# A change to a kernel

A Trainium2 kernel in raw Bass. Each change is traced through the code before it is run; then its result is given, and at the end why.

## The inputs

The reference program's inputs, by name, type and shape:

~~~text
L0_attn_hidden_states: float32 [8, 256, 128]
L0_attn_in_proj_w: float32 [512, 128]
L0_attn_conv_w: float32 [256, 32, 4]
L0_attn_conv_b: float32 [256]
L0_attn_ln_g: float32 [256]
L0_attn_ln_b: float32 [256]
L0_attn_fc_w: float32 [128, 256]
L0_attn_fc_b: float32 [128]
L0_attn_cproj_w: float32 [256, 128]
L0_attn_cproj_b: float32 [256]
L0_attn_out_w: float32 [128, 256]
L0_ffn_gate_w: float32 [8, 128]
L0_ffn_w1: float32 [8, 128, 352]
L0_ffn_w2: float32 [8, 352, 128]
L0_ffn_w3: float32 [8, 128, 352]
L1_attn_Wqkv: float32 [128, 384]
L1_attn_bqkv: float32 [384]
L1_attn_Wout: float32 [128, 128]
L1_attn_bout: float32 [128]
L1_attn_omega: float32 [8, 32]
L1_ffn_w1_w: float32 [512, 128]
L1_ffn_w1_s: float32 [512]
L1_ffn_w2_w: float32 [512, 128]
L1_ffn_w2_s: float32 [512]
L1_ffn_h1_w: float32 [512, 512]
L1_ffn_h1_s: float32 [512]
L1_ffn_h2_w: float32 [512, 512]
L1_ffn_h2_s: float32 [512]
L1_ffn_w3_w: float32 [128, 512]
L1_ffn_w3_s: float32 [128]
~~~

## The kernel

This version passes the check below. Parts that the changes do not touch are left out, as marked.

~~~python
import numpy as np
import concourse.bass as bass
from concourse import mybir
from contextlib import ExitStack
P = 128
BATCHES, SEQ, D = 8, 256, 128
TOKENS = BATCHES * SEQ
TILES = SEQ // P
INNER, TAPS, GROUPS = 256, 4, 8
PAD = TAPS - 1
EXPERTS, TOP_K, HIDDEN = 8, 2, 352
HIDDEN_TILES = -(-HIDDEN // P)
SLOT_TILES = TOKENS * TOP_K // P + EXPERTS - 1
# ... lines 14 to 28 left out
REGION = TOKENS + P
ROWS = EXPERTS * REGION + DUMMY_TILES * P
HEADS, FEATS = 16, 32
HEAD_DIM = D // HEADS
GROUP_HEADS = P // FEATS
HEAD_GROUPS = HEADS // GROUP_HEADS
FF = 512
FF_TILES = FF // P
ATTENTION_STEPS, MLP_LAG = 12, 3
EARLY = 2
FLY = 3
# ... lines 40 to 48 left out
C_IDENT, C_BEFORE, C_KVMASK = 0, P, 2 * P
# ... lines 50 to 59 left out
def steps(engine, count, lag, step, ahead=0, first=0, left=0):
# ... lines 61 to 66 left out
def attention(step, first=0, end=ATTENTION_STEPS):
    for s in range(first, end):
        step(s)
def alone(engine, carrier):
    engine.sem_inc(carrier, 1)
def live(n, count):
    return not isinstance(n, int) or 0 <= n < count
def wait(engine, semaphore, value):
    if not isinstance(value, int) or value > 0:
        engine.wait_ge(semaphore, value)
def build(nc, A, out):
    fp32, f32r, bf16 = mybir.dt.float32, mybir.dt.float32r, mybir.dt.bfloat16
    u32, i32 = mybir.dt.uint32, mybir.dt.int32
    ALU, ACT, AX = mybir.AluOpType, mybir.ActivationFunctionType, mybir.AxisListType
    ctx = ExitStack()
    with ctx:
        def sb(name, shape, dt=fp32):
            return ctx.enter_context(nc.sbuf_tensor("sb_" + name, shape, dt))
        def sems(prefix, names):
            return {n: ctx.enter_context(nc.semaphore(f"{prefix}_{n}")) for n in names.split()}
# ... lines 87 to 89 left out
        ident = const[:, C_IDENT:C_IDENT + P]
# ... lines 91 to 102 left out
        w2 = sb("w2", [P, EXPERTS, HIDDEN_TILES, D])
        qk_w = sb("qk_w", [P, 2, P])
# ... lines 105 to 111 stand in the diff
        ff_s = sb("ff_s", [P, 4, FF_TILES])
        ff_out_s = sb("ff_out_s", [P, D])
# ... lines 114 to 117 left out
        before = sb("before", [P, P], bf16)
        ones_bf = sb("ones_bf", [P, P], bf16)
        ones = sb("ones", [P, FEATS])
# ... lines 121 to 129 left out
        mid_out = sb("mid_out", [P, D])
        w13_hi = sb("w13_hi", [P, EXPERTS, 2 * HIDDEN], f32r)
# ... lines 132 to 138 stand in the diff
        xT_hi, xT_lo = sb("xT_hi", [P, 2, PAD + SEQ], f32r), sb("xT_lo", [P, 2, PAD + SEQ], f32r)
        touched = sb("touched", [P, 1])
# ... lines 141 to 147 left out
        res = sb("res", [P, TILES * D])
        x1T = sb("x1T", [P, SEQ])
        stats = sb("stats", [P, TILES, 6])
        mv = sb("mv", [P, TILES, 2])
        veps = sb("veps", [P, TILES])
        rstd = sb("rstd", [P, TILES])
# ... lines 154 to 157 left out
        stats_h = sb("stats_h", [P, TILES, 6])
        mv_h = sb("mv_h", [P, TILES, 2])
        veps_h = sb("veps_h", [P, TILES])
        rstd_hs = sb("rstd_hs", [P, 2, TILES])
        rstd_h = rstd_hs[:, 0, :]
# ... lines 163 to 170 left out
        earlier = sb("earlier", [P, TILES, EXPERTS], bf16)
# ... lines 172 to 201 left out
        hid_room, hidT_room, act1_room, rows_in, f_res, ff_out = (stage[:, a:b] for a, b in zip(starts, starts[1:]))
# ... lines 203 to 208 left out
        hid, hidT = (r.rearrange("p (j f) -> p j f", j=FLY) for r in (hid_room, hidT_room))
# ... lines 210 to 213 left out
        x_kept = rows_by_k[:, :, :, 0, 0:D]
        kv_turned = hT[:, 0, 0, :]
        kvT = hT[:, 0, 1, 0:P].rearrange("p (g c) -> p g c", c=FEATS)
        sum1 = work[:, 0, 0:SEQ].rearrange("p (t d) -> p t d", d=D)
        res2_of = (res, work[:, 0, SEQ:])
        v_rooms = room(xT_in)[:, :, SEQ:].rearrange("p (n t) (g c) -> p n t g c", t=TILES, c=2 * FEATS)
        own_column = v_rooms[:, 0, 0, :, FEATS:]
        x2T = work[:, 1, SEQ:]
# ... lines 222 to 228 stand in the diff
        x3T_hi, x3T_lo = (over(w, 0, BATCHES, SEQ) for w in (w13_hi, w13_lo))
        a_hi, a_lo = (over(w, TOKENS, FF_TILES, SEQ) for w in (w13_hi, w13_lo))
# ... lines 231 to 237 stand in the diff
        f_last = room(xT_in)[:, :, 0:SEQ]
        f_out = work[:, 2, 0:TILES * D]
        odd = sb("odd", [P, 2 * FF_TILES + 1])
        odd_any = sb("odd_any", [P, 2 * FF_TILES + 1])
        odd_i = sb("odd_i", [FEATS, 1], i32)
# ... lines 243 to 250 stand in the diff
            return ps[:, bank + m % 2, m // 2 * SEQ:(m // 2 + 1) * SEQ]
        def second_bank(b, m):
            return ps[:, 4 + (m + 2) % 4, 0:SEQ] if isinstance(b, int) and b == 0 else half_bank(4, m)
        ld = sems("ld", "const bias front x_first x conv w13_a w13_b w2 att ff ff_h0 ff_h1")
        wt = sems("wt", "before memset hid_zero conv_mm front_hi front_lo fc_g conv_b3 cproj_bb small_mm small out_b3 zero_rows moe_hi moe_lo att_hi att_lo ff_hi ff_lo fi_hi fi_lo ff_out odd_any odd_mm odd_i")
        g0 = sems("g0", "x_hi x_lo front gate h mv rstd pre tr pre_tr hT fc mid out res"
# ... lines 257 to 259 left out
        carrier = sems("carrier", "dve pool")
        tb = sems("tb", "ends step ready rest")
        mo = sems("mo", "tr hi lo up act1 hid hid_tr hidT down out stored_ahead")
# ... lines 263 to 269 stand in the diff
        block = ctx.enter_context(nc.Block())
        def loaded(engine, table, first, count, most):
            return nc.values_load_multi_w_load_instructions(table[0:1, bass.ds(first, count)], engines=(engine,),
                                                            min_val=0, max_val=most, skip_runtime_bounds_check_because="the table is built within these bounds")[1]
        @block.sync
        def _(sp):
# ... lines 276 to 282 left out
            for half, sem in enumerate((ld["w13_a"], ld["w13_b"])):
                part = slice(half * EXPERTS // 2, (half + 1) * EXPERTS // 2)
                sp.dma_start(w13[:, part, :], A["w13"][:, part, :]).then_inc(sem, 16)
# ... lines 286 to 289 left out
            for tile, src in ((qk_b, "qk_b"), (wv, "wv"), (bv, "bv"), (wout, "wout"), (bout, "bout")):
# ... lines 291 to 304 left out
            def pads(first, count):
                end = loaded(mybir.EngineType.SP, ends, first, count, EXPERTS * REGION)
# ... lines 307 to 354 left out
        def _(pool):
# ... lines 356 to 393 left out
            def route_step(i):
# ... lines 395 to 398 left out
                if i == 6:
                    pool.wait_ge(wt["moe_lo"], EXPERTS)
                    pool.memset(hid[:, :, :], 0.0).then_inc(wt["hid_zero"], 1)
# ... lines 402 to 410 left out
            def split_qk(i):
                if i == 0:
                    pool.wait_ge(ld["att"], 16 * 7)
                    nc.gpsimd.tensor_copy(qk_hi[:, :, :], qk_w[:, :, :]).then_inc(wt["att_hi"], 1)
# ... lines 415 to 426 stand in the diff
                    nc.gpsimd.tensor_copy(fi_hi, ff_in).then_inc(wt["fi_hi"], 1)
                else:
                    pool.wait_ge(wt["fi_hi"], 1)
                    nc.gpsimd.tensor_tensor(fi_lo, ff_in, fi_hi.bitcast(fp32), ALU.subtract).then_inc(wt["fi_lo"], 1)
# ... lines 431 to 433 left out
            def split_bout(n):
                less = [const[:, C_SPLIT + k:C_SPLIT + k + 1] for k in range(3)]
                part, rest = b_part[:, 0:D], b_rest[:, 0:D]
# ... lines 437 to 439 left out
                elif n in (1, 4):
                    nc.gpsimd.tensor_scalar(part, bout3[:, :], less[n // 4], None, ALU.mult).then_inc(at["bout3"], 1)
                elif n in (2, 5):
                    nc.gpsimd.tensor_tensor(rest, bout[:, :] if n == 2 else rest, part, ALU.subtract).then_inc(at["bout3"], 1)
# ... lines 444 to 446 left out
                    nc.gpsimd.tensor_scalar(bout3[:, :], rest, less[2], None, ALU.mult).then_inc(at["bout3"], 1)
            def prepare(n):
# ... lines 449 to 455 stand in the diff
                    scaled_out()
                elif n < 14:
                    split_bout(n - 7)
            def store_answers(t):
                pool.wait_ge(mo["out"], t + 1 + max(0, 4 - t // 2))
                wait(pool, mo_out[t % FLY], 16 * ((t - AHEAD) // FLY))
                alone(pool, carrier["pool"])
                nc.gpsimd.indirect_dma_start(
                    answers[:, :], bass.IndirectOffsetOnAxis(ap=routed_row(t)[:, AT_DEST:AT_DEST + 1].bitcast(u32), axis=0),
                    routed_row(t)[:, 0:D], None).then_inc(mo["stored_ahead"] if t < AHEAD else mo_out[t % FLY], 16)
            def answers_sum(b):
                if live(b, BATCHES):
# ... lines 468 to 484 stand in the diff
            def x3_root(b):
                if live(b, BATCHES):
# ... lines 487 to 497 stand in the diff
                b = i - 3
                if live(b, BATCHES):
                    inverse_root(ff["mv"], ff["rstd"], b + 1, mv, veps, rstd, TILES)
                if live(i, BATCHES):
                    for m in range(FF_TILES // 2 if isinstance(i, int) and i in (1, BATCHES - 1) else FF_TILES):
                        pool.wait_ge(ff["a_hi"], FF_TILES * i + m + 1)
                        nc.gpsimd.tensor_tensor(a_lo[:, m, :], f_a[:, m, :], a_hi[:, m, :].bitcast(fp32), ALU.subtract).then_inc(ff["a_lo"], 1)
            for t in range(31):
                store_answers(t)
                if t >= AHEAD - 1:
                    prepare(t - AHEAD + 1)
# ... lines 509 to 516 stand in the diff
                x2_root(1)
# ... lines 518 to 523 stand in the diff
                for c in range(GROUP_HEADS):
# ... lines 525 to 541 stand in the diff
            mlp_rest(1)
            steps(pool, BATCHES, MLP_LAG, mlp_rest, ahead=1, first=EARLY)
        @block.scalar
        def _(act):
            act.dma_start(w_gate[:, :], A["w_gate"]).then_inc(ld["front"], 16)
            act.dma_start(const[:, :], A["const"]).then_inc(ld["const"], 16)
            act.dma_start(conv_b[:, :], A["conv_b"]).then_inc(ld["bias"], 16)
# ... lines 549 to 552 left out
            nc.scalar.activation(front_hi[:, TAPS, :], w_gate[:, :], ACT.Copy).then_inc(wt["front_hi"], 1)
            for t in range(2):
                act.wait_ge(wt["conv_mm"], t + 1)
                nc.scalar.activation(front_hi[:, 0:TAPS, t * P:(t + 1) * P],
                                     ps[:, t, :].rearrange("p (k o) -> p k o", o=P), ACT.Copy).then_inc(wt["front_hi"], 1)
            def high_part(b):
# ... lines 559 to 561 left out
                nc.scalar.activation(xT_hi[:, b % 2, :], xT_in[:, b, :], ACT.Copy).then_inc(g0["x_hi"], 1)
# ... lines 563 to 643 left out
            def expert_step(t):
# ... lines 645 to 647 left out
                if t in SPLIT_AT:
                    r = SPLIT_AT.index(t)
                    act.wait_ge(ld["ff_h0"] if r < FF_TILES else ld["ff_h1"], 16)
                    nc.scalar.activation(fh_hi[:, r, :], ff_h[r // FF_TILES][:, r % FF_TILES, :], ACT.Copy).then_inc(wt["ff_hi"], 1)
            for t in range(6, 39):
                expert_step(t)
# ... lines 654 to 699 stand in the diff
                    act.wait_ge(wt["ff_lo"], 2 * FF_TILES)
                    act.wait_ge(at["res"], BATCHES)
                    act.wait_ge(at["x2"], BATCHES)
                    act.wait_ge(at["lo"], BATCHES)
                    act.wait_ge(at["v_tok"], BATCHES)
# ... lines 705 to 740 left out
            biased_and_squared(0, 1)
            key_exps(0)
# ... lines 743 to 751 stand in the diff
            mlp_first(1, (2,))
# ... lines 753 to 767 left out
        def _(dve):
            V = nc.vector
            def by_tile(rows):
                return rows.rearrange("p (t d) -> p t d", d=D)
            def split(hi, lo, src, sem_hi, sem_lo, n):
# ... lines 773 to 785 left out
            def moments(src, stats_, mv_, tiles, width, sem, n):
                row_sums(src, stats_, tiles, width, sem)
                row_moments(stats_, mv_, tiles, sem, n)
            def normalise(dst, src, mv_, rstd_, tiles, width, sem):
                for t in range(tiles):
                    cols = slice(t * width, (t + 1) * width)
# ... lines 792 to 794 left out
            def normalise_rows(b, src, mv_, rstd_, sem):
                for t in range(TILES):
                    last = V.scalar_tensor_tensor(x_kept[:, b, t, :], src[:, t * D:(t + 1) * D], mv_[:, t, 0:1],
                                                  rstd_[:, t:t + 1].to_broadcast([P, D]), ALU.subtract, ALU.mult)
                last.then_inc(sem, 1)
            V.memset(earlier[:, :, :], 0.0).then_inc(wt["before"], 1)
            dve.wait_ge(ld["const"], 16)
            V.tensor_copy(before[:, :], const[:, C_BEFORE:C_BEFORE + P]).then_inc(wt["before"], 1)
# ... lines 803 to 811 left out
            V.tensor_copy(first_rows[:, :], const[:, C_ROW:C_ROW + max(PHASE_TILES)]).then_inc(wt["before"], 1)
# ... lines 813 to 983 left out
            def place(b):
# ... lines 985 to 1034 left out
            def scaled_product(b):
# ... lines 1036 to 1038 left out
                for t in range(TILES):
                    cols = slice(t * D, (t + 1) * D)
# ... lines 1041 to 1047 left out
                V.tensor_tensor(res_of[b % 2][:, 0:SEQ], ps[:, 7, 0:SEQ], x_in[:, b, :], ALU.add).then_inc(g0["res"], 1)
# ... lines 1049 to 1156 left out
            def expert_step(t):
# ... lines 1158 to 1160 left out
                if t - 1 in SPLIT_AT:
                    r = SPLIT_AT.index(t - 1)
                    dve.wait_ge(wt["ff_hi"], r + 1)
                    V.tensor_tensor(fh_lo[:, r, :], ff_h[r // FF_TILES][:, r % FF_TILES, :], fh_hi[:, r, :].bitcast(fp32),
                                    ALU.subtract).then_inc(wt["ff_lo"], 1)
# ... lines 1166 to 1174 left out
            def odd_weights():
                dve.wait_ge(wt["odd_any"], 2 * FF_TILES + 1)
                V.tensor_scalar(odd_any[:, :], odd[:, :], 0.0, None, ALU.not_equal).then_inc(wt["odd_any"], 1)
# ... lines 1178 to 1196 stand in the diff
                    moments(res2_of[b % 2], stats_of[b % 2], mv_of[b % 2], TILES, D, at["mv"], b + 1)
            def x2_norm(b):
                if live(b, BATCHES):
                    dve.wait_ge(at["rstd"], 2 * b + 2)
                    normalise_rows(b, res2_of[b % 2], mv_of[b % 2], rstd_of[b % 2], at["x2"])
            def biased_v(b):
                if live(b, BATCHES):
                    if b == 0:
                        dve.wait_ge(at["ones"], 2)
                    dve.wait_ge(at["v_mm"], b + 1)
                    wait(dve, at["kv_mm"], b - 1)
                    by_group = "p (t g c) -> p t g c"
                    for t in range(TILES):
                        last = V.tensor_tensor(v_rooms[:, b % 2, t, :, 0:FEATS],
                                               ps[:, 2, t * D:(t + 1) * D].rearrange("p (g c) -> p g c", c=FEATS),
                                               bv[:, :].rearrange("p (g c) -> p g c", c=FEATS), ALU.add)
                    last.then_inc(at["v_tok"], 1)
            def own_sums(b):
# ... lines 1215 to 1221 stand in the diff
                                    own.unsqueeze(2).to_broadcast([P, HEAD_GROUPS, GROUP_HEADS, HEAD_DIM]),
                                    const[:, C_KVMASK:C_KVMASK + FEATS].rearrange("p (h d) -> p h d", d=HEAD_DIM).unsqueeze(1).to_broadcast(
                                        [P, HEAD_GROUPS, GROUP_HEADS, HEAD_DIM]), ALU.mult).then_inc(at["kv"], 1)
# ... lines 1225 to 1234 left out
            def x3_residual(b):
                if live(b, BATCHES):
# ... lines 1237 to 1271 stand in the diff
                        n = FF_TILES * i + m
                        dve.wait_ge(ff["silu"], n + 1)
                        wait(dve, ff["a_lo"], FF_TILES * i if isinstance(i, int) and i == 2 else n - FF_TILES + 1)
                        V.scalar_tensor_tensor(f_a[:, m, :], ps[:, first_bank(i, m), SEQ:], ff_s[:, 1, m:m + 1],
                                               f_silu[:, m, :], ALU.mult, ALU.mult).then_inc(ff["act"], 1)
            def shared_low_parts(b):
                for m in range(FF_TILES // 2, FF_TILES):
                    dve.wait_ge(ff["a_hi"], FF_TILES * b + m + 1)
                    V.tensor_tensor(a_lo[:, m, :], f_a[:, m, :], a_hi[:, m, :].bitcast(fp32), ALU.subtract).then_inc(ff["a_lo"], 1)
            def mlp_rest(i):
                b = i - 3
                if live(b, BATCHES):
# ... lines 1284 to 1286 left out
                    V.tensor_tensor(by_tile(f_res), out_rows, x_kept[:, b, :, :], ALU.add).then_inc(ff["res"], 1)
                    dve.wait_ge(ff["res"], b + 1)
                    moments(f_res, stats, mv, TILES, D, ff["mv"], b + 1)
                    dve.wait_ge(ff["rstd"], 2 * b + 2)
# ... lines 1291 to 1296 left out
            def low_parts_of_second(b, tiles=range(FF_TILES)):
                for m in tiles:
                    if live(b, BATCHES):
# ... lines 1300 to 1303 left out
                        hi, lo = g_rooms(b)
# ... lines 1305 to 1315 left out
                        V.tensor_copy(a_hi[:, m, :], f_a[:, m, :]).then_inc(ff["a_hi"], 1)
            def mlp_step(i):
# ... lines 1318 to 1348 stand in the diff
            mlp_first(0, (0, 1))
            x3_residual(7)
            mlp_first(0, (2, 3))
            parts_of_first(0)
# ... lines 1353 to 1369 left out
        def _(pe):
            mm, transpose = nc.tensor.matmul, nc.tensor.transpose
            def mm3(dst, lhs, rhs, start, stop):
                mm(dst, lhs[0], rhs[0], start=start, stop=False)
                mm(dst, lhs[0], rhs[1], start=False, stop=False)
                return mm(dst, lhs[1], rhs[0], start=False, stop=stop)
# ... lines 1376 to 1397 left out
            def front(b, t, part):
# ... lines 1399 to 1403 left out
                def x_at(tap):
                    cols = slice(t * P + tap, t * P + tap + P)
# ... lines 1406 to 1419 left out
            def transposes(b):
                pe.wait_ge(g0["h"], b + 1)
                wait(pe, g0["hT"], b)
                for t in range(TILES):
                    for k in range(2):
                        cols = slice((2 * t + k) * P, (2 * t + k + 1) * P)
# ... lines 1426 to 1514 left out
            def up_products(u):
                if live(u, SLOT_TILES):
# ... lines 1517 to 1525 left out
                    for w in range(2):
                        cols = slice(w * HIDDEN, (w + 1) * HIDDEN)
# ... lines 1528 to 1579 left out
                down_product(t - 4)
            for t in range(6, 39):
                expert_step(t)
            def odd_weights():
                pe.wait_ge(wt["odd_any"], 2 * FF_TILES + 2)
                pe.wait_ge(mo["lo"], SLOT_TILES)
                mm(ps[0:FEATS, 0, 0:2 * FF_TILES + 1], ones[:, :], odd_any[:, :], start=True, stop=True).then_inc(wt["odd_mm"], 1)
            def x2_transposes(b):
# ... lines 1588 to 1604 stand in the diff
                        last = mm(ps[:, 2, t * D:(t + 1) * D], x2T[:, t * P:(t + 1) * P], wv[:, :], start=True, stop=True)
                    last.then_inc(at["v_mm"], 1)
            def keys_or_queries(b, part):
                if live(b, BATCHES):
# ... lines 1609 to 1650 stand in the diff
                if live(b, BATCHES):
                    if b == 0:
                        pe.wait_ge(at["tiny3"], 1)
                    pe.wait_ge(at["kv"], b + 1)
                    pe.wait_ge(at["qp"], b + 1)
                    wait(pe, at["res3"], b)
# ... lines 1657 to 1665 left out
            def attention_rows(b):
                if live(b, BATCHES):
# ... lines 1668 to 1670 left out
                    for t in range(TILES):
                        dst = ps[:, 3, t * D:(t + 1) * D]
                        mm(dst, ones_bf[:, :], bout3[:, :], start=True, stop=False)
                        last = mm(dst, att[:, t * P:(t + 1) * P], wout[:, :], start=False, stop=True)
                    last.then_inc(at["out"], 1)
            def x3_transposes(b):
# ... lines 1677 to 1696 stand in the diff
                mm(dst, w_hi, x_hi, start=start, stop=False)
                last = mm(dst, w_hi, x_lo, start=False, stop=stop and exact)
                return last if exact else mm(dst, w_lo, x_hi, start=False, stop=stop)
            def first_layer(i, tiles, exact):
                pe.wait_ge(at["x3_lo"], i + 1)
                for m in tiles:
                    n = FF_TILES * i + m
                    if not isinstance(i, int) or i > 0:
                        wait(pe, ff["act"], (1 if isinstance(i, int) and i == 1 else n, n - 3, n - 3, n - 2)[m])
                    for w in range(2):
                        rows = slice(m * P, (m + 1) * P)
# ... lines 1708 to 1710 left out
            def square_layer(layer, b, tiles, x_hi, x_lo, ready, read, done, exact):
# ... lines 1712 to 1714 left out
                for m in tiles:
                    rows = slice(m * P, (m + 1) * P)
# ... lines 1717 to 1724 left out
            def square_layer_by_rows(layer, tiles, x_hi, x_lo, ready, done, exact):
                for k in range(FF_TILES):
                    pe.wait_ge(ready, k + 1)
                    for m in tiles:
                        rows = slice(m * P, (m + 1) * P)
# ... lines 1730 to 1786 left out
            x2_transposes(1)
            values(0)
            expert_step(42)
# ... lines 1790 to 1800 stand in the diff
            query_products(0)
            attention(attention_step, first=4, end=ATTENTION_STEPS - 1)
            def mlp(exact):
# ... lines 1804 to 1808 left out
                pe.wait_ge(at["res3"], BATCHES)
# ... lines 1810 to 1836 left out
def layouts(a):
    f = np.float32
    tiled = lambda w: np.ascontiguousarray(w.reshape(-1, P, w.shape[-1]).transpose(1, 0, 2))
    cols = lambda v: np.ascontiguousarray(v.reshape(-1, P).T)
    rows = lambda v: np.ascontiguousarray(np.broadcast_to(v[None, :], (P, v.shape[0])))
    A = {}
# ... lines 1843 to 1863 left out
    A["gate_wT"] = np.ascontiguousarray(a["L0_ffn_gate_w"].T)
    A["w13"] = np.ascontiguousarray(np.concatenate([a["L0_ffn_w1"], a["L0_ffn_w3"]], 2).transpose(1, 0, 2))
    w2 = np.zeros((EXPERTS, HIDDEN_TILES * P, D), f)
# ... lines 1867 to 1883 stand in the diff
    A["ff_h"] = np.ascontiguousarray(np.concatenate([tiled(np.ascontiguousarray(a[n].T)) for n in ("L1_ffn_h1_w", "L1_ffn_h2_w")], 1))
    A["ff_s"] = np.ascontiguousarray(np.stack([cols(a[f"L1_ffn_{n}_s"]) for n in ("w1", "w2", "h1", "h2")], 1))
# ... lines 1886 to 1898 left out
    for n in range(3):
        part = (left.view(np.uint32) & np.uint32(0xffff0000)).view(f)
# ... lines 1901 to 1915 left out
    arrays, A = {}, {}
    for name, a in laid.items():
        arrays[f"in_{name}"] = a
        A[name] = nc.dram_tensor(f"in_{name}", a.shape, mybir.dt.from_np(a.dtype), kind="ExternalInput").ap()
# ... lines 1920 to 1923 left out
~~~

## The check

Each version is built for the chip and then run in the instruction-level simulator with its race detector on. The run must end, and the outputs must be finite and agree with the reference within bounds. A version can fail by a data race, a semaphore race, a deadlock, NaN or inf, wrong values, a read of memory that it has not written, or a refusal by the build. The simulator fills memory that was never written with NaN and refuses most reads of bytes that still belong to an earlier tile.

## Change 1, to the kernel above

~~~diff
--- before.py
+++ after.py
@@ -105,7 +105,7 @@
         qk_b = sb("qk_b", [P, 2])
         wv = sb("wv", [P, D])
         bv = sb("bv", [P, D])
-        omega = sb("omega", [P, 2, 2 * P])
+        omega = sb("omega", [P, 4, P])[:, 0:2, :]
         wout = sb("wout", [P, D])
         bout = sb("bout", [P, D])
         ff_in = conv_bd[:, :, :]
@@ -132,7 +132,7 @@
         w13_lo = sb("w13_lo", [P, EXPERTS, 2 * HIDDEN], f32r)
         sb("gap_before_qk", [P, 16])
         qk_hi, qk_lo = sb("qk_hi", [P, 2, P], f32r), sb("qk_lo", [P, 2, P], f32r)
-        om_hi, om_lo = sb("om_hi", [P, 2, 2 * P], f32r), sb("om_lo", [P, 2, 2 * P], f32r)
+        sb("gap_after_qk", [P, 8 * P])
         fh_hi, fh_lo = sb("fh_hi", [P, 2 * FF_TILES, FF], f32r), sb("fh_lo", [P, 2 * FF_TILES, FF], f32r)
         sb("gap_after_fh", [P, 16])
         ff_out_w = sb("ff_out_w", [P, FF_TILES, D])
@@ -222,7 +222,7 @@
         rden, att = work[:, 2, SEQ:], work[:, 3, 0:SEQ]
         x2_hi, x2_lo = ([w[:, n, 0:SEQ] for n in range(2)] for w in (xT_hi, xT_lo))
         st = room(x_in)[:, :, 0:SEQ]
-        kp = hidT_room[:, 0:TILES * HEADS * FEATS].rearrange("p (t f) -> p t f", t=TILES)
+        kp = hidT_room[:, 0:TILES * HEADS * FEATS].rearrange("p (g t f) -> p g t f", g=HEAD_GROUPS, t=TILES)
         qp = act1_room[:, 0:HEAD_GROUPS * SEQ].rearrange("p (g t) -> p g t", t=SEQ)
         def over(parts, first, n, k):
             return parts[:, :, :].rearrange("p e c -> p (e c)")[:, first:first + n * k].rearrange("p (n k) -> p n k", k=k)
@@ -231,7 +231,6 @@
         g_hi, g_lo = (over(w, TOKENS + FF_TILES * SEQ, FF_TILES, SEQ) for w in (w13_hi, w13_lo))
         def g_rooms(b):
             return (x3T_hi[:, 0:FF_TILES, :], x3T_lo[:, 0:FF_TILES, :]) if isinstance(b, int) and b == BATCHES - 1 else (g_hi, g_lo)
-        st_hi, st_lo = (over(w, TOKENS + 2 * FF_TILES * SEQ, 4, SEQ) for w in (w13_hi, w13_lo))
         fi_hi, fi_lo = (over(w, 0, 2, FF) for w in (front_hi, front_lo))
         f_silu = work[:, 0:2, :].rearrange("p n (m t) -> p (n m) t", t=SEQ)
         f_a, f_g = room(x_in)[:, :, 0:SEQ], room(x_in)[:, :, SEQ:]
@@ -243,8 +242,9 @@
         ps = ctx.enter_context(nc.psum_tensor("ps", [P, 8, 512], fp32))
         in_bank, opening_bank = (1, 2, 3, 1), (1, 2, 6, 7)
         front_ps = (ps[:, 0:2, :], ps[:, 2:4, :])
-        def x3_rows(b):
-            return ps[:, 0, 0:SEQ] if b < BATCHES - 1 else f_res
+        features = ps[:, 4:4 + HEAD_GROUPS, SEQ:]
+        def qk_ps(b, part):
+            return ps[:, 7 if isinstance(b, int) and b == 0 and part == 0 else 1, (1 - part) * SEQ:(2 - part) * SEQ]
         def first_bank(i, m):
             return opening_bank[m] if isinstance(i, int) and i == 0 else in_bank[m]
         def half_bank(bank, m):
@@ -263,7 +263,7 @@
         mo_out = [ctx.enter_context(nc.semaphore(f"mo_stored{j}")) for j in range(FLY)]
         mo_in = [ctx.enter_context(nc.semaphore(f"mo_loaded{j}")) for j in range(FLY)]
         at_got = [ctx.enter_context(nc.semaphore(f"at_got{b}")) for b in range(BATCHES)]
-        at = sems("at", "ones sum1 res mv rstd x2 tr x2T lo qk st st_hi st_lo v_mm v_tok"
+        at = sems("at", "ones sum1 res mv rstd x2 tr x2T lo qk st v_mm v_tok"
                   " kf kp qf qp kv_mm kv_turned kv nd rden att out bout3 tiny3"
                   " res3 mv3 rstd3 x3 tr3 x3_hi x3_lo")
         ff = sems("ff", "in_mm silu act a_hi a_lo g1 g_hi g_lo g2 h1_mm h2_mm out_mm res mv rstd out stored")
@@ -415,12 +415,6 @@
                 else:
                     pool.wait_ge(wt["att_hi"], 1)
                     nc.gpsimd.tensor_tensor(qk_lo[:, :, :], qk_w[:, :, :], qk_hi[:, :, :].bitcast(fp32), ALU.subtract).then_inc(wt["att_lo"], 1)
-            def split_omega(i):
-                if i == 0:
-                    nc.gpsimd.tensor_copy(om_hi[:, :, :], omega[:, :, :]).then_inc(wt["att_hi"], 1)
-                else:
-                    pool.wait_ge(wt["att_hi"], 2)
-                    nc.gpsimd.tensor_tensor(om_lo[:, :, :], omega[:, :, :], om_hi[:, :, :].bitcast(fp32), ALU.subtract).then_inc(wt["att_lo"], 1)
             def split_ff_in(i):
                 if i == 0:
                     pool.wait_ge(ld["ff"], 16 * 4)
@@ -449,7 +443,7 @@
                 if n < 2:
                     split_qk(n)
                 elif n < 4:
-                    split_omega(n - 2)
+                    return
                 elif n < 6:
                     split_ff_in(n % 2)
                 elif n == 6:
@@ -468,17 +462,17 @@
                     pool.wait_ge(at_got[b], 16)
                     wait(pool, at["res"], b)
                     nc.gpsimd.tensor_tensor(sum1[:, :, :], got(b)[:, :, 0, :], got(b)[:, :, 1, :], ALU.add).then_inc(at["sum1"], 1)
+            def x2_residual(b):
+                if live(b, BATCHES):
+                    pool.wait_ge(at["sum1"], b + 1)
+                    wait(pool, at["x2"], b - 1)
+                    nc.gpsimd.tensor_tensor(res2_of[b % 2][:, :].rearrange("p (t d) -> p t d", d=D), sum1[:, :, :],
+                                            x_kept[:, b, :, :], ALU.add).then_inc(at["res"], 1)
             def low_x2(b):
                 if live(b, BATCHES):
                     pool.wait_ge(at["x2T"], b + 1)
                     wait(pool, at["qk"], 2 * b - 2)
                     nc.gpsimd.tensor_tensor(x2_lo[b % 2], x2T, x2_hi[b % 2].bitcast(fp32), ALU.subtract).then_inc(at["lo"], 1)
-            def low_parts(b, part):
-                if live(b, BATCHES):
-                    n, used = (slice(0, 2), at["qf"]) if part else (slice(2, 4), at["kf"])
-                    pool.wait_ge(at["st_hi"], 2 * b + part + 1)
-                    wait(pool, used, b)
-                    nc.gpsimd.tensor_tensor(st_lo[:, n, :], st[:, n, :], st_hi[:, n, :].bitcast(fp32), ALU.subtract).then_inc(at["st_lo"], 1)
             def x2_root(b):
                 if live(b, BATCHES):
                     inverse_root(at["mv"], at["rstd"], b + 1, mv_of[b % 2], veps, rstd_of[b % 2], TILES)
@@ -487,11 +481,10 @@
                     inverse_root(at["mv3"], at["rstd3"], b + 1, mv_h, veps_h, rstd_h, TILES)
             def attention_step(s):
                 answers_sum(s)
-                low_parts(s - 4, 1)
                 x3_root(s - 6)
                 x2_root(s - 1)
-                low_parts(s - 3, 0)
                 low_x2(s - 2)
+                x2_residual(s)
             def mlp_first(i):
                 pass
             def mlp_rest(i):
@@ -509,8 +502,10 @@
             def attention_first():
                 store_answers(31)
                 answers_sum(0)
+                x2_residual(0)
                 store_answers(32)
                 answers_sum(1)
+                x2_residual(1)
                 x2_root(0)
                 store_answers(33)
                 store_answers(34)
@@ -518,6 +513,7 @@
                 low_x2(0)
                 store_answers(35)
                 answers_sum(2)
+                x2_residual(2)
                 pool.wait_ge(wt["ff_lo"], 2 * FF_TILES)
                 pool.memset(own_column, 0.0).then_inc(at["ones"], 1)
                 pool.wait_ge(at["ones"], 1)
@@ -525,17 +521,16 @@
                     last = pool.memset(own_column[:, c, c * HEAD_DIM:(c + 1) * HEAD_DIM], 1.0)
                 last.then_inc(at["ones"], 1)
                 store_answers(36)
-                low_parts(0, 0)
                 store_answers(37)
                 low_x2(1)
                 store_answers(38)
-                low_parts(0, 1)
                 x2_root(2)
                 answers_sum(3)
-                low_parts(1, 0)
+                x2_residual(3)
                 low_x2(2)
                 x2_root(3)
                 answers_sum(4)
+                x2_residual(4)
             attention_first()
             attention(attention_step, first=5, end=ATTENTION_STEPS + 1)
             x3_root(7)
@@ -654,46 +649,41 @@
             def biased_and_squared(b, part):
                 if live(b, BATCHES):
                     act.wait_ge(at["qk"], 2 * b + part + 1)
-                    wait(act, at["st_lo"], 2 * b - 1 + part)
-                    w, n = (0, 0) if part else (1, 2)
-                    product = ps[:, 7, (1 - part) * SEQ:(2 - part) * SEQ]
+                    wait(act, at["qf"] if part else at["kf"], b)
+                    w = 1 - part
                     if b == 0:
                         act.wait_ge(wt["ff_lo"], FF_TILES)
-                    low, high = slice(0, 64), slice(64, 128)
-                    nc.scalar.activation(st[low, n, :], product[low, :], ACT.Identity, bias=qk_b[low, w:w + 1])
-                    nc.scalar.activation(st[high, n + 1, :], product[high, :], ACT.Identity, bias=qk_b[high, w:w + 1])
-                    nc.scalar.activation(st[high, n, :], product[low, :], ACT.Square, bias=qk_b[low, w:w + 1])
-                    nc.scalar.activation(st[low, n + 1, :], product[high, :], ACT.Square, bias=qk_b[high, w:w + 1]).then_inc(at["st"], 1)
+                    nc.scalar.activation(st[:, 2 * part, :], qk_ps(b, part), ACT.Identity, bias=qk_b[:, w:w + 1])
+                    nc.scalar.activation(st[:, 2 * part + 1, :], qk_ps(b, part), ACT.Square, bias=qk_b[:, w:w + 1]).then_inc(at["st"], 1)
             def key_exps(b):
                 if live(b, BATCHES):
                     act.wait_ge(at["kf"], b + 1)
                     wait(act, at["kv_mm"], b)
-                    nc.scalar.activation(kp[:, :, :], ps[:, 4:6, :], ACT.Exp).then_inc(at["kp"], 1)
+                    nc.scalar.activation(kp[:, :, :, :].rearrange("p g t f -> p g (t f)"), features, ACT.Exp).then_inc(at["kp"], 1)
             def query_exps(b):
                 if live(b, BATCHES):
                     act.wait_ge(at["qf"], b + 1)
                     wait(act, at["nd"], b)
-                    nc.scalar.activation(qp[:, :, :].rearrange("p g t -> p (g t)"),
-                                         ps[:, 4:6, :].rearrange("p a t -> p (a t)"), ACT.Exp).then_inc(at["qp"], 1)
+                    nc.scalar.activation(qp[:, :, :], features, ACT.Exp).then_inc(at["qp"], 1)
             def turned_x2(b):
                 if live(b, BATCHES):
                     act.wait_ge(at["tr"], b + 1)
                     wait(act, at["qk"], 2 * b - 2)
-                    nc.scalar.activation(x2_hi[b % 2], ps[:, 6, 0:SEQ], ACT.Copy)
+                    nc.scalar.activation(x2_hi[b % 2], ps[:, 0, 0:SEQ], ACT.Copy)
                     wait(act, at["v_mm"], b)
                     wait(act, at["lo"], b)
-                    nc.scalar.activation(x2T, ps[:, 6, 0:SEQ], ACT.Copy).then_inc(at["x2T"], 1)
+                    nc.scalar.activation(x2T, ps[:, 0, 0:SEQ], ACT.Copy).then_inc(at["x2T"], 1)
             def high_x3(b):
                 if live(b, BATCHES):
                     act.wait_ge(at["tr3"], b + 1)
                     nc.scalar.activation(x3T_hi[:, b, :], ps[:, 0, SEQ:], ACT.Copy).then_inc(at["x3_hi"], 1)
             def attention_step(s):
-                biased_and_squared(s - 4, 1)
-                high_x3(s - 7)
-                key_exps(s - 4)
-                biased_and_squared(s - 3, 0)
-                turned_x2(s - 2)
-                query_exps(s - 4)
+                query_exps(s - 3)
+                turned_x2(s - 1)
+                biased_and_squared(s - 2, 1)
+                key_exps(s - 2)
+                high_x3(s - 5)
+                biased_and_squared(s - 1, 0)
             def mlp_first(i, tiles=range(FF_TILES)):
                 if isinstance(i, int) and i == 0:
                     act.wait_ge(ld["ff"], 16 * 4)
@@ -743,9 +733,11 @@
             biased_and_squared(1, 0)
             query_exps(0)
             turned_x2(2)
-            attention(attention_step, first=5)
+            biased_and_squared(1, 1)
+            key_exps(1)
+            biased_and_squared(2, 0)
+            attention(attention_step, first=4, end=ATTENTION_STEPS - 1)
             nc.scalar.activation(touched[:, :], ones[:, 0:1], ACT.Silu)
-            high_x3(5)
             mlp_first(0)
             mlp_first(1, (0, 1))
             high_x3(6)
@@ -1178,19 +1170,6 @@
             def odd_count():
                 dve.wait_ge(wt["odd_mm"], 1)
                 V.tensor_reduce(odd_i[:, :], ps[0:FEATS, 0, 0:2 * FF_TILES + 1], axis=AX.X, op=ALU.max).then_inc(wt["odd_i"], 1)
-            def high_parts(b, part):
-                if live(b, BATCHES):
-                    dve.wait_ge(at["st"], 2 * b + part + 1)
-                    wait(dve, at["qf"] if part else at["kf"], b)
-                    if b == 0:
-                        dve.wait_ge(mo["up"], SLOT_TILES)
-                    n = slice(0, 2) if part else slice(2, 4)
-                    V.tensor_copy(st_hi[:, n, :], st[:, n, :]).then_inc(at["st_hi"], 1)
-            def x2_residual(b):
-                if live(b, BATCHES):
-                    dve.wait_ge(at["sum1"], b + 1)
-                    wait(dve, at["x2"], b - 1)
-                    V.tensor_tensor(by_tile(res2_of[b % 2][:, :]), sum1[:, :, :], x_kept[:, b, :, :], ALU.add).then_inc(at["res"], 1)
             def x2_moments(b):
                 if live(b, BATCHES):
                     dve.wait_ge(at["res"], b + 1)
@@ -1215,7 +1194,7 @@
                 if live(b, BATCHES):
                     dve.wait_ge(at["kv_mm"], b + 1)
                     wait(dve, at["nd"], b)
-                    V.transpose(kv_turned, ps[:, 1, 0:2 * P]).then_inc(at["kv_turned"], 1)
+                    V.transpose(kv_turned, ps[:, 2, SEQ:]).then_inc(at["kv_turned"], 1)
                     dve.wait_ge(at["kv_turned"], b + 1)
                     own = kv_turned[:, 0:HEAD_GROUPS * (FEATS + HEAD_DIM)].rearrange("p (g c) -> p g c", c=FEATS + HEAD_DIM)[:, :, 0:HEAD_DIM]
                     V.tensor_tensor(kvT.rearrange("p g (h d) -> p g h d", d=HEAD_DIM),
@@ -1237,35 +1216,32 @@
                     dve.wait_ge(at["out"], b + 1)
                     dve.wait_ge(at["x2"], b + 1)
                     wait(dve, at["x3"], b)
-                    if b < BATCHES - 1:
-                        wait(dve, at["x3_hi"], b)
-                    V.tensor_tensor(by_tile(x3_rows(b)), by_tile(ps[:, 3, 0:SEQ]), x_kept[:, b, :, :], ALU.add).then_inc(at["res3"], 1)
+                    V.tensor_tensor(by_tile(f_res), by_tile(ps[:, 3, 0:SEQ]), x_kept[:, b, :, :], ALU.add).then_inc(at["res3"], 1)
             def x3_moments(b):
                 if live(b, BATCHES):
                     dve.wait_ge(at["res3"], b + 1)
-                    moments(x3_rows(b), stats_h, mv_h, TILES, D, at["mv3"], b + 1)
+                    moments(f_res, stats_h, mv_h, TILES, D, at["mv3"], b + 1)
             def x3_norm(b):
                 if live(b, BATCHES):
                     dve.wait_ge(at["rstd3"], 2 * b + 2)
-                    normalise_rows(b, x3_rows(b), mv_h, rstd_h, at["x3"])
+                    normalise_rows(b, f_res, mv_h, rstd_h, at["x3"])
             def low_x3(b):
                 if live(b, BATCHES):
                     dve.wait_ge(at["x3_hi"], b + 1)
                     V.tensor_tensor(x3T_lo[:, b, :], ps[:, 0, SEQ:], x3T_hi[:, b, :].bitcast(fp32), ALU.subtract).then_inc(at["x3_lo"], 1)
             def attention_step(s):
-                x3_residual(s - 6)
-                high_parts(s - 4, 1)
-                x3_moments(s - 6)
-                low_x3(s - 7)
-                x2_residual(s)
+                biased_v(s - 3)
                 inverse_sums(s - 5)
-                high_parts(s - 3, 0)
                 attended(s - 5)
+                own_sums(s - 4)
                 x3_norm(s - 6)
+                if s < ATTENTION_STEPS:
+                    x3_residual(s - 5)
                 x2_moments(s)
                 x2_norm(s - 1)
-                biased_v(s - 3)
-                own_sums(s - 4)
+                if s < ATTENTION_STEPS:
+                    low_x3(s - 6)
+                    x3_moments(s - 5)
             def mlp_first(i, tiles=range(FF_TILES)):
                 for m in tiles:
                     if live(i, BATCHES):
@@ -1318,31 +1294,23 @@
                 mlp_first(i)
                 mlp_rest(i)
             expert_step(36)
-            x2_residual(0)
             expert_step(37)
             x2_moments(0)
             expert_step(38)
-            x2_residual(1)
             x2_norm(0)
             expert_step(39)
             x2_moments(1)
             expert_step(40)
             x2_norm(1)
             expert_step(41)
-            x2_residual(2)
-            high_parts(0, 0)
             x2_moments(2)
             odd_weights()
             biased_v(0)
-            high_parts(0, 1)
             x2_norm(2)
-            high_parts(1, 0)
-            x2_residual(3)
             x2_moments(3)
+            biased_v(1)
             own_sums(0)
             x2_norm(3)
-            biased_v(1)
-            x2_residual(4)
             x2_moments(4)
             odd_count()
             attention(attention_step, first=5, end=ATTENTION_STEPS + 1)
@@ -1588,17 +1556,19 @@
                 if live(b, BATCHES):
                     pe.wait_ge(at["x2"], b + 1)
                     wait(pe, at["x2T"], b)
+                    wait(pe, at["x3_lo"], b - 4)
                     if b == 0:
                         pe.wait_ge(g0["x1T"], BATCHES)
                         pe.wait_ge(g0["row"], BATCHES)
                         pe.wait_ge(tb["ready"], PHASES)
                     for t in range(TILES):
-                        last = transpose(ps[:, 6, t * P:(t + 1) * P], x_kept[:, b, t, :], ident)
+                        last = transpose(ps[:, 0, t * P:(t + 1) * P], x_kept[:, b, t, :], ident)
                     last.then_inc(at["tr"], 1)
             def values(b):
                 if live(b, BATCHES):
                     pe.wait_ge(at["x2T"], b + 1)
                     wait(pe, at["v_tok"], b)
+                    wait(pe, at["kv_turned"], b - 1)
                     if b == 0:
                         pe.wait_ge(mo["act1"], SLOT_TILES)
                     for t in range(TILES):
@@ -1609,42 +1579,42 @@
                     pe.wait_ge(at["lo"], b + 1)
                     wait(pe, at["st"], 2 * b + part)
                     if b == 0:
-                        pe.wait_ge(wt["att_lo"], 2)
+                        pe.wait_ge(wt["att_lo"], 1)
                     w = 1 - part
-                    mm3(ps[:, 7, w * SEQ:(w + 1) * SEQ], (qk_hi[:, w, :], qk_lo[:, w, :]),
+                    mm3(qk_ps(b, part), (qk_hi[:, w, :], qk_lo[:, w, :]),
                         (x2_hi[b % 2], x2_lo[b % 2]), True, True).then_inc(at["qk"], 1)
+            group_rows = [slice(g * FEATS, (g + 1) * FEATS) for g in range(HEAD_GROUPS)]
             def key_features(b):
                 if live(b, BATCHES):
-                    pe.wait_ge(at["st_lo"], 2 * b + 1)
+                    pe.wait_ge(at["st"], 2 * b + 1)
                     wait(pe, at["qp"], b)
                     if b == 0:
                         pe.wait_ge(mo["out"], SLOT_TILES)
                     for t in range(TILES):
                         cols = slice(t * P, (t + 1) * P)
                         for n in range(2):
-                            last = mm3(ps[:, 4 + t, n * 256:(n + 1) * 256], (st_hi[:, 2 + n, cols], st_lo[:, 2 + n, cols]),
-                                       (om_hi[:, n, :], om_lo[:, n, :]), True, True)
+                            for g, rows in enumerate(group_rows):
+                                last = mm(features[:, g, cols], st[rows, n, cols], omega[rows, n, :], start=n == 0, stop=n == 1)
                     last.then_inc(at["kf"], 1)
             def query_features(b):
                 if live(b, BATCHES):
-                    pe.wait_ge(at["st_lo"], 2 * b + 2)
+                    pe.wait_ge(at["st"], 2 * b + 2)
                     pe.wait_ge(at["kp"], b + 1)
-                    for g in range(HEAD_GROUPS):
-                        n, cols = g // 2, slice((g % 2) * P, (g % 2 + 1) * P)
-                        last = mm3(ps[:, 4 + g // 2, (g % 2) * SEQ:(g % 2 + 1) * SEQ], (om_hi[:, n, cols], om_lo[:, n, cols]),
-                                   (st_hi[:, n, :], st_lo[:, n, :]), True, True)
+                    for n in range(2):
+                        for g, rows in enumerate(group_rows):
+                            last = mm(features[:, g, :], omega[rows, n, :], st[rows, 2 + n, :], start=n == 0, stop=n == 1)
                     last.then_inc(at["qf"], 1)
             def key_sums(b):
                 if live(b, BATCHES):
                     pe.wait_ge(at["kp"], b + 1)
-                    pe.wait_ge(at["v_tok"], b + 1)
+                    pe.wait_ge(at["v_tok"], min(b + 2, BATCHES))
                     wait(pe, at["kv"], b)
                     for part in range(2):
                         for t in range(TILES):
-                            by_place = kp[:, t, :].rearrange("p (g h f) -> p h g f", h=GROUP_HEADS, f=FEATS)
+                            by_place = kp[:, :, t, :].rearrange("p g (h f) -> p h g f", f=FEATS)
                             for c in range(GROUP_HEADS):
                                 kept = own_column[:, c, :] if part else v_rooms[:, b % 2, t, c, 0:FEATS]
-                                last = mm(ps[32 * c:32 * c + 32, 1, part * P:(part + 1) * P], kept, by_place[:, c, :, :],
+                                last = mm(ps[32 * c:32 * c + 32, 2, SEQ + part * P:SEQ + (part + 1) * P], kept, by_place[:, c, :, :],
                                           start=t == 0, stop=t == TILES - 1)
                     last.then_inc(at["kv_mm"], 1)
             def query_products(b):
@@ -1677,20 +1647,21 @@
                 if live(b, BATCHES):
                     pe.wait_ge(at["x3"], b + 1)
                     wait(pe, at["x3_lo"], b)
+                    pe.wait_ge(at["x2T"], min(b + 5, BATCHES))
                     if b == 0:
                         pe.wait_ge(wt["odd_i"], 1)
                     for t in range(TILES):
                         last = transpose(ps[:, 0, SEQ + t * P:SEQ + (t + 1) * P], x_kept[:, b, t, :], ident)
                     last.then_inc(at["tr3"], 1)
             def attention_step(s):
-                x2_transposes(s - 1)
                 values(s - 2)
                 query_features(s - 3)
+                x2_transposes(s - 1)
                 keys_or_queries(s - 2, 1)
                 key_sums(s - 3)
+                key_features(s - 2)
                 attention_rows(s - 4)
                 x3_transposes(s - 5)
-                key_features(s - 2)
                 keys_or_queries(s - 1, 0)
                 query_products(s - 3)
             def mlp_product(dst, w_hi, w_lo, x_hi, x_lo, start, stop, exact):
@@ -1790,11 +1761,11 @@
             keys_or_queries(0, 1)
             key_features(0)
             keys_or_queries(1, 0)
+            values(1)
             query_features(0)
             x2_transposes(2)
-            values(1)
+            keys_or_queries(1, 1)
             key_sums(0)
-            keys_or_queries(1, 1)
             odd_weights()
             key_features(1)
             keys_or_queries(2, 0)
@@ -1867,17 +1838,17 @@
     w2[:, :HIDDEN] = a["L0_ffn_w2"]
     A["w2"] = np.ascontiguousarray(w2.reshape(EXPERTS, HIDDEN_TILES, P, D).transpose(2, 0, 1, 3))
     wq, bq = a["L1_attn_Wqkv"], a["L1_attn_bqkv"]
-    half = D // 2
     A["qk_w"] = np.ascontiguousarray(np.stack([wq[:, 0:D], wq[:, D:2 * D]], 1))
     A["qk_b"] = np.ascontiguousarray(np.stack([bq[0:D], bq[D:2 * D]], 1))
     by_place = np.arange(D).reshape(HEAD_GROUPS, GROUP_HEADS, HEAD_DIM).transpose(1, 0, 2).reshape(-1)
     A["wv"] = np.ascontiguousarray(wq[:, 2 * D:][:, by_place])
     A["bv"] = rows(bq[2 * D:][by_place])
-    om = np.zeros((P, 2 * P), f)
-    for n in range(HEADS // 2):
-        om[n * HEAD_DIM:(n + 1) * HEAD_DIM, n * FEATS:(n + 1) * FEATS] = a["L1_attn_omega"]
-        om[half + n * HEAD_DIM:half + (n + 1) * HEAD_DIM, n * FEATS:(n + 1) * FEATS] = -0.5
-    A["omega"] = np.ascontiguousarray(np.stack([om, np.concatenate([om[half:], om[:half]], 0)], 1))
+    om = np.zeros((P, 2, P), f)
+    for n in range(HEADS):
+        rows_of_head, place = slice(n * HEAD_DIM, (n + 1) * HEAD_DIM), n % GROUP_HEADS
+        om[rows_of_head, 0, place * FEATS:(place + 1) * FEATS] = a["L1_attn_omega"]
+        om[rows_of_head, 1, place * FEATS:(place + 1) * FEATS] = -0.5
+    A["omega"] = om
     A["wout"] = np.ascontiguousarray(a["L1_attn_Wout"])
     A["bout"] = rows(a["L1_attn_bout"])
     A["ff_in"] = np.ascontiguousarray(np.stack([a["L1_ffn_w1_w"].T, a["L1_ffn_w2_w"].T], 1))
~~~

### Trace

1. Hunks in order.
- `omega` becomes a [P,2,P] slice of a [P,4,P] allocation (2048 bytes, as before). `om_hi`/`om_lo` become an 8*P gap (4096 bytes, as before).
- `kp` is viewed as (g t f). `st_hi`/`st_lo` and `x3_rows` go. `features = ps[:, 4:8, SEQ:]` and `qk_ps` (banks 7 and 1) arrive.
- Semaphores `st_hi` and `st_lo` go.
- GpSimd: `split_omega` and `low_parts` go, and `x2_residual` comes in from VectorE.
- ScalarE: `st` is written by two full-height activations. The exps read `features`. `turned_x2` reads bank 0, columns 0:256 (was bank 6). The schedule is reordered.
- VectorE: `high_parts` and `x2_residual` go. `own_sums` reads bank 2, columns 256:512. The x3 residual goes to `f_res`.
- TensorE: `x2_transposes` write bank 0, 0:256. `keys_or_queries` write `qk_ps`. The feature matmuls are fp32 with K=32. `key_sums` write bank 2 SEQ:. The order changes.
- Host: `om` becomes [P,2,P].

2. Are the K=32 operands legal? `group_rows` are 0:32, 32:64, 64:96 and 96:128, used for both `st[rows, ...]` and `omega[rows, ...]`, so both start at a quadrant. The Trainium skill's PSUM page warns that different row tiles must not write one bank at once. Group g writes only bank 4+g, so the four row tiles never share a bank here. In one bank, n=0 starts and n=1 stops before t=1 begins, so no open group is cleared.

3. Do the numbers agree? Rows of head h hold omega at place h%4, columns 32*(h%4). Group g covers heads 4g to 4g+3, so a K=32 product gives exactly that group's 4*32 features. Plane 1 holds -0.5 against `st[:, 2*part+1]`, the square; plane 0 meets the identity. `part` 0 is keys (`st[rows, n, cols]`, n=0,1) and part 1 is queries (`st[rows, 2 + n, :]`). The indices match.

4. `st` reuse: `biased_and_squared` now waits for `at["kf"]` or `at["qf"]` to reach b, which TensorE raises after it has read `st` of b-1. That replaces the `st_lo` wait.

5. Removed `st_lo` waits on TensorE: `key_features` waits `at["st"]` for 2b+1 and `query_features` for 2b+2. ScalarE raises `st` in the order (0,0), (0,1), (1,0), (1,1), so each count names the right part. `wt["att_lo"]` falls from 2 to 1, matching the single remaining `split_qk` increment.

6. Bank 7 columns 256:512 serve `qk_ps(0, 0)` and group 3 of `features`. `key_features(0)` waits `st` >= 1, which follows ScalarE's reads of that product. Ordered.

7. Bank 1: `keys_or_queries(b, part)` waits `st` for 2b+part, so the previous product has been read before the other half of bank 1 is written. Its last user in the expert phase, and the destinations in `query_products`, stand in left-out lines, so no finding rests on them.

8. Bank 2: `values(b)` writes 0:256 and `key_sums` writes 256:512. `values(1)` waits `kv_turned` for b-1 = 0, so it needs no wait. `values(2)` waits `kv_turned` >= 1, and `key_sums(0)` waits `v_tok` >= min(2,8) = 2. VectorE reads in either half are thus kept off TensorE's writes to the other.

9. Bank 0 halves in steady state: `x3_transposes(b)` waits `x2T` >= min(b+5, 8), and `x2_transposes(b)` waits `x3_lo` >= b-4. For b=5, `x3_lo` >= 1 follows the reads of x3 tile 0. These two users exclude each other.

10. Who else uses bank 0? `odd_weights` on TensorE: `mm(ps[0:FEATS, 0, 0:2 * FF_TILES + 1], ...)`, that is partitions 0:32, columns 0:9. `odd_count` on VectorE reads the same words. Before the change columns 0:256 of bank 0 held `x3_rows`, written by VectorE after `odd_count` in its own queue. Now they hold the turned x2, and columns 0:9 overlap it.

11. Is the odd product ordered against x2 tile 2? The new TensorE order is `query_features(0)`, `x2_transposes(2)`, `keys_or_queries(1, 1)`, `key_sums(0)`, `odd_weights()`. ScalarE's `turned_x2(2)` reads `ps[:, 0, 0:SEQ]` twice after `tr` >= 3, then raises `x2T` to 3. TensorE's waits between:
- `keys_or_queries(1, 1)`: `lo` >= 2 and `st` >= 3. The third `st` is `biased_and_squared(1, 0)`, which ScalarE issues before `turned_x2(2)`.
- `key_sums(0)`: `kp` >= 1 and `v_tok` >= 2. `v_tok` 2 follows `values(1)` and VectorE's `biased_v(1)`, neither needing `x2T` 3.
- `odd_weights`: `odd_any` >= 10 and `mo["lo"]` >= 39. VectorE's `odd_weights`, which makes the last increment of `odd_any`, is issued before `biased_v(0)`; the rest belongs to the weights and the expert phase.

None requires `x2T` >= 3. The odd matmul may write columns 0:9 while ScalarE reads them or before it does. That is an unordered write against a read.

12. Is the odd result safe until `odd_count` reads it? After `odd_weights` TensorE runs `key_features(1)`, `keys_or_queries(2, 0)`, `query_products(0)`, then step 4: `values(2)`, `query_features(1)`, `x2_transposes(3)`. That last one writes bank 0, 0:256 after `x2` >= 4 and `x2T` >= 3; `x3_lo` >= -1 is no wait. VectorE order is `own_sums(0)`, `x2_norm(3)`, `x2_moments(4)`, `odd_count()`. The fourth `x2` comes from `x2_norm(3)`, two calls before `odd_count`. Of the printed waits in between on VectorE's counts, `kv` >= 1 and `kv_turned` >= 1 come from `own_sums(0)` and `v_tok` >= 2 from `biased_v(1)`, earlier still. `wt["odd_i"]` is first awaited in `x3_transposes(0)`, which is step 5. So `x2_transposes(3)` can overwrite the nine columns before the reduction, and `x2_moments(4)` may hold VectorE back on `res` >= 5.

13. Could a left-out line order these? `x2_transposes`, `odd_weights`, `odd_count` and both call lists are printed. The source of `tiny3` is not, but it is awaited in `query_products(0)`, after the odd matmul, so it cannot close step 11.

14. Remaining: `x2_residual` on GpSimd touches only SBUF tensors, legal there. Its `sum1` wait is kept. `answers_sum(b)` waits `res` >= b, raised by the preceding residual on the same queue, so no cycle appears.

15. Weighing: the arithmetic and most bank hand-overs hold, but bank 0 columns 0:9 now have two owners. Unordered pairs follow, among them the odd matmul against `turned_x2(2)`, and `x2_transposes(3)` against `odd_count`. The first is met earlier and exists on every schedule as a missing order. A corrupted odd count or x2 value would only be a consequence. The forecast is a data race in PSUM bank 0.

Verdict before the run: it fails with a data race (chance of passing: 7 in 100).

### Result

The version failed with a data race.

~~~text
PsumBankConflict: PSUM bank conflict (core 0): PE WRITE(ps) and the earlier Activation READ(ps) both use PSUM bank 0, partitions 0-31, and nothing orders them: the earlier instruction is Activation instruction #219 and engine PE is only synchronized with Activation instructions through #216.
Prior Instruction I-1782 : ACT Activation wait:S[at_lo]>=2 out=[dt.float32@sb_work_set+768:[[2048, 128], [1, 256]]] in=[dt.float32@ps_set:[[4096, 128], [1, 256]], 0, 1, 0] func=ActivationFunctionType.Copy  update:S[at_x2T]++1
Current Instruction I-6943 :  PE Matmult wait:S[mo_lo]>=39 out=[dt.float32@ps_set:[[4096, 32], [1, 9]]] in=[dt.float32@sb_odd_any_set:[[9, 128], [1, 9]], dt.float32@sb_ones_set:[[32, 128], [1, 32]]] start_tensor_calc=True stop_tensor_calc=True tile_size=(128, 32) tile_position=(0, 0)  update:S[wt_odd_mm]++1
~~~

## Trying a fix

Steps 10 to 12 found this. PE's odd product waits `mo_lo` >= 39, its output is [1, 9] of bank 0, and PE is synchronized only through Activation #216. The prior read, #219, raises `at_x2T` in `turned_x2(2)`. Step 12's second pair, `x2_transposes(3)` against `odd_count`, is mended too.

~~~diff
--- before.py
+++ after.py
@@ -1311,7 +1311,7 @@
             biased_v(1)
             own_sums(0)
+            odd_count()
             x2_norm(3)
             x2_moments(4)
-            odd_count()
             attention(attention_step, first=5, end=ATTENTION_STEPS + 1)
             mlp_first(0, (0, 1))
@@ -1551,4 +1551,5 @@
             def odd_weights():
                 pe.wait_ge(wt["odd_any"], 2 * FF_TILES + 2)
+                pe.wait_ge(at["x2T"], 3)
                 pe.wait_ge(mo["lo"], SLOT_TILES)
                 mm(ps[0:FEATS, 0, 0:2 * FF_TILES + 1], ones[:, :], odd_any[:, :], start=True, stop=True).then_inc(wt["odd_mm"], 1)
@@ -1558,4 +1559,6 @@
                     wait(pe, at["x2T"], b)
                     wait(pe, at["x3_lo"], b - 4)
+                    if b == 3:
+                        pe.wait_ge(wt["odd_i"], 1)
                     if b == 0:
                         pe.wait_ge(g0["x1T"], BATCHES)
~~~

`x2T` >= 3 puts the odd product after both reads in `turned_x2(2)`; `odd_i` >= 1 puts `x2_transposes(3)` after the reduction. Both producers can finish first: `turned_x2(2)` needs only work issued before the odd product, and `odd_count` now stands straight after `own_sums(0)`, ahead of the `res` >= 5 wait. No semaphore count changes. The remaining risk is a second bank conflict hidden by the first, for example in bank 1, whose left-out users cannot be counted. Chance of passing: 80 in 100.

The patched version passed the check.

The run confirms that the three hunks together pass; it does not prove any of them alone, and the patched version was not run on a chip. It cures the fault. It gives up the overlap of the odd product with `turned_x2(2)` and holds `x2_norm(3)` behind `odd_count`. With that move, `x2` >= 4 already follows the reduction, so the `odd_i` wait likely adds a second guard, and the one in `x3_transposes` becomes redundant.

## Why change 1 failed

The rule is one owner at a time for a PSUM bank and quadrant: the Trainium skill's PSUM page says that two engines there at once raise `PSUM_COLLISION`. Before the change the turned x2 lay in bank 6, and columns 0:256 of bank 0 were next written by VectorE's `x3_residual`, queued after `odd_count`. A chip can be harmed: a collision, or nine x2 columns overwritten before they are read (not run).

The trace in hindsight. The forecast was right, by the right cause. Step 11 decided it: it found `st` >= 3 the newest ScalarE count awaited, while `x2T` >= 3 is not awaited until `values(2)`. Recounted: 2*4+2 = 10 for `odd_any`, 39 for `mo["lo"]`, 9 columns.

Step 12's second race also follows from the printed orders, unless something unprinted in `query_products(0)`, such as the source of `tiny3`, orders it. No run showed it, since the first race stopped the only failing run. The patched version orders that pair as well, so its pass does not tell whether the race was there. Step 7 left bank 1's earlier users to left-out lines; the patched version keeps that layout and shows no complaint from the simulator. Step 5's first `st` increment is in unprinted lines.

To carry over. When a PSUM tile is moved to another bank, list every remaining user of that bank in the same quadrants, one-off products included. For each pair of accesses on different engines, reads and writes alike, find the wait, or the chain of waits and queue order, that puts the later one after the earlier one has completed.
